# A change to a kernel

A Trainium2 kernel in raw Bass. Each change is traced through the code before it is run; then its result is given, and at the end why.

## The inputs

From the reference program:

~~~python
kernel_name = 'mk_gnn_ffn_d1_gnn_r32_958f5f'
~~~

The reference program's inputs, by name, type and shape:

~~~text
x: float32 [3125, 256]
src: int32 [50000]
dst: int32 [50000]
edge_attr_5: float32 [50000, 5]
node_type_19: int32 [3125]
L0_gnn_Wk: float32 [19, 256, 192]
L0_gnn_bk: float32 [19, 192]
L0_gnn_Wq: float32 [19, 256, 192]
L0_gnn_bq: float32 [19, 192]
L0_gnn_Wv: float32 [19, 256, 192]
L0_gnn_bv: float32 [19, 192]
L0_gnn_Wa: float32 [19, 512, 256]
L0_gnn_ba: float32 [19, 256]
L0_gnn_gamma: float32 [19, 256]
L0_gnn_beta: float32 [19, 256]
L0_gnn_w_time: float32 [32]
L0_gnn_b_time: float32 [32]
L0_ffn_gate_w: float32 [256, 16]
L0_ffn_gate_b: float32 [16]
L0_ffn_w1: float32 [16, 256, 512]
L0_ffn_b1: float32 [16, 512]
L0_ffn_w2: float32 [16, 512, 256]
L0_ffn_b2: float32 [16, 256]
L0_ffn_gamma: float32 [256]
L0_ffn_beta: float32 [256]
~~~

## The kernel

This version passes the check below. Parts that the changes do not touch are left out, as marked.

~~~python
from contextlib import ExitStack
import concourse.bass as bass
from concourse import mybir
P = 128
F32 = mybir.dt.float32
BF16 = mybir.dt.bfloat16
I32 = mybir.dt.int32
ALU = mybir.AluOpType
ACT = mybir.ActivationFunctionType
AX_X = mybir.AxisListType.X
RMAX = bass.bass_isa.ReduceOp.max
NODES = 3125
EDGES = 50000
TILES = -(-NODES // P)
TYPES = 19
IN = 256
KC = IN // P
PROJ = 192
TD = 32
HEADS = 4
DK = 56
HD = HEADS * DK
HEAD_SCALE = 1.0 / 56.0 ** 0.5
EPS = 1e-5
WCOLS = 2 * PROJ + DK
ROW = 2 * HD
# ... lines 27 to 29 left out
EC = 400
HG = 20
C = 4
BLOCKS = 2 * TILES
WIN = 8
WCOL = WIN * C
GMAX = -(-(2 * EDGES // C + BLOCKS + 4 * WIN) // 16) * 16
UNITS = EC // 4
PAD_SLOT = 1.3e7
ROUND = 1.5 * 2.0 ** 23
# ... lines 40 to 46 stand in the diff
EW = KC * FF + FC * IN + FC
class Chain:
    def __init__(self, eng, sem):
        self.eng, self.sem, self.base, self.n = eng, sem, 0, 0
# ... lines 51 to 58 stand in the diff
    def at(self, base):
        self.base, self.n = base, 0
def build(nc, cst, ids, attr, x, types, Wk, Wv, Wq, bk, bv, bq, Wa, ba, gb, wt, bt,
          gate_w, gate_b, ew, b2, fgb, out):
    with ExitStack() as ctx:
        def sb(name, shape, dt=F32):
# ... lines 65 to 76 stand in the diff
        fills_i = sb("fills_i", [P, 4], I32)
# ... lines 78 to 91 stand in the diff
            def __init__(self, at=0):
                self.at = at
            def take(self, *shape, dt=F32):
                n = 1
                for s in shape:
                    n *= s
                words = n if dt != BF16 else (n + 1) // 2
                v = arena[:, self.at:self.at + words]
                self.at += words
                assert self.at <= ARENA, self.at
                if dt != F32:
                    v = v.bitcast(dt)
                if len(shape) == 2:
                    v = v.rearrange("p (a b) -> p a b", a=shape[0])
                elif len(shape) == 3:
                    v = v.rearrange("p (a b c) -> p a b c", a=shape[0], b=shape[1])
                elif len(shape) == 4:
                    v = v.rearrange("p (a b c d) -> p a b c d", a=shape[0], b=shape[1], c=shape[2])
                return v
        bank = [ctx.enter_context(nc.psum_tensor(f"bank{i}", [P, 512], F32)) for i in range(8)]
        s1 = Arena()
        ids_i = s1.take(2, EC, dt=I32)
        tmp_i = s1.take(2, EC, dt=I32)
        idf = s1.take(2, EC)
# ... lines 116 to 122 stand in the diff
        identb = s1.take(P, dt=BF16)
        lohs = s1.take(2, 4, 2, dt=BF16)
        oht = s1.take(2, 4, P)
        junk = s1.take(4, P)
        ohhf = s1.take(4, TILES)
        selp = s1.take(4, 2, TILES)
        selv = s1.take(4, 2)
        rank = s1.take(4)
        rtot = s1.take(4)
        rank_i = s1.take(4, dt=I32)
        quad_i = s1.take(4, dt=I32)
        quad = s1.take(4)
# ... lines 135 to 141 stand in the diff
        maxdeg = s1.take(TILES)
        chunks_i = s1.take(TILES, dt=I32)
        chunks = s1.take(TILES)
        startf = s1.take(BLOCKS + 1)
        fillf = s1.take(4)
        at_hist = s1.at
# ... lines 148 to 156 left out
        bq_rest = s2.take(PROJ - DK)
        xt = s2.take(KC, P)
        xtile = s2.take(2, IN)
        oh_type = s2.take(P)
        kvt = s2.take(ROW)
# ... lines 162 to 184 stand in the diff
        at_b = s4.at
        w_low = s4.take(TYPES, IN)
        xm4 = arena[:, at_b:at_b + TYPES * IN].rearrange("p (t k n) -> p t k n", t=TYPES, k=KC)
        b_out = s4.take(IN)
# ... lines 189 to 213 left out
        gb16 = s5.take(EXPERTS)
        b2_sb = s5.take(IN)
        gt_sb = s5.take(P)
        gstat = s5.take(EXPERTS)
# ... lines 218 to 230 stand in the diff
        def chunk_range(eng, b):
            lo = eng.value_load(start_i[0:1, bass.ds(b, 1)], min_val=0, max_val=GMAX - 64)
            hi = eng.value_load(start_i[0:1, bass.ds(b + 1, 1)], min_val=1, max_val=GMAX - 48)
            return lo, hi
        def chunk_total(eng):
            return eng.value_load(start_i[0:1, BLOCKS:BLOCKS + 1], min_val=BLOCKS, max_val=GMAX - 48)
        def flat(ap):
            return ap.rearrange("p o n -> p (o n)")
        @block.sync
        def _(sp):
            sp.dma_start(con[:, :], cst).then_inc(S["s_con"], 16)
# ... lines 242 to 245 left out
            for k in range(2):
                sp.dma_start(kv[0:1, HD * k:HD * k + HD], zero[0:1, 0:HD]).then_inc(S["s_kvz"], 16)
            for l in range(2):
                sp.wait_ge(S["s_start"], l + 1)
                lo = sp.value_load(fills_i[0:1, 2 * l:2 * l + 1], min_val=0, max_val=GMAX // 16 - 1)
                hi = sp.value_load(fills_i[0:1, 2 * l + 1:2 * l + 2], min_val=1, max_val=GMAX // 16)
                with sp.Fori(lo, hi, 1) as i:
                    sp.dma_start(ell_fill[bass.ds(i, 1), :, :].rearrange("o p w -> (o p) w"),
                                 zero[:, :]).then_inc(S["s_fill"], 16)
            sp.wait_ge(S["s_slot"], 2 * UNITS)
            sp.wait_ge(s_sc[0], 64 * UNITS)
            sp.wait_ge(s_sc[1], 64 * UNITS)
            for k in range(KC):
                sp.dma_start(w_kvq[:, k, :, 0:PROJ], Wk[:, k, :, :]).then_inc(S["s_w"], 16)
                sp.dma_start(w_kvq[:, k, :, PROJ:2 * PROJ], Wv[:, k, :, :]).then_inc(S["s_w"], 16)
                sp.dma_start(w_kvq[:, k, :, 2 * PROJ:WCOLS], Wq[:, k, :, 0:DK]).then_inc(S["s_w"], 16)
                sp.dma_start(q_rest[:, k, :, :], Wq[:, k, :, DK:PROJ]).then_inc(S["s_w"], 16)
            sp.dma_start(b_kvq[0:TYPES, 0:PROJ], bk).then_inc(S["s_w"], 16)
            sp.dma_start(b_kvq[0:TYPES, PROJ:2 * PROJ], bv).then_inc(S["s_w"], 16)
            sp.dma_start(b_kvq[0:TYPES, 2 * PROJ:WCOLS], bq[:, 0:DK]).then_inc(S["s_w"], 16)
            sp.dma_start(bq_rest[0:TYPES, :], bq[:, DK:PROJ]).then_inc(S["s_w"], 16)
            sp.dma_start(typrow_i, types.to_broadcast([P, TILES * P])).then_inc(S["s_typ"], 16)
            with sp.Fori(0, TILES, 1) as t:
                row = sp.snap(t * P + 1)
                sp.wait_ge(S["s_kout"], 3 * t + 3)
                sp.dma_start(kv[bass.ds(row, P), :], kvt).then_inc(S["s_kvw"], 16)
            sp.wait_ge(S["s_kvw"], 16 * TILES)
            total = chunk_total(sp)
            sp.dma_start(wtb[:, 0, :], wt.to_broadcast([P, TD])).then_inc(S["s_wt"], 16)
            sp.dma_start(wtb[:, 1, :], bt.to_broadcast([P, TD])).then_inc(S["s_wt"], 16)
# ... lines 276 to 297 stand in the diff
                    sp.wait_ge(S["s_w4m"], 1)
                sp.dma_start(w_low, Wa[:, KC + k, :, :]).then_inc(s_w4[k], 16)
            sp.dma_start(b_out[0:TYPES, :], ba).then_inc(S["s_gb"], 16)
            sp.dma_start(gb_sb[0:TYPES, :], gb).then_inc(S["s_gb"], 16)
            sp.dma_start(typrow4_i, types.to_broadcast([P, TILES * P])).then_inc(S["s_typ4"], 16)
# ... lines 303 to 308 left out
            sp.dma_start(fgb_sb, fgb.to_broadcast([P, 2 * IN])).then_inc(S["s_w5"], 16)
# ... lines 310 to 323 left out
        def _(pool):
            pool.memset(dummy[:, :], 0.0).then_inc(S["s_hold"], 1)
            def hold(n):
                pool.wait_ge(S["s_hold"], n)
                pool.tensor_tensor(dummy[:, 0:1], dummy[:, 1:2], dummy[:, 2:3], ALU.add).then_inc(S["s_hold"], 1)
            for l in range(2):
# ... lines 330 to 332 left out
                hi = pool.value_load(fills_i[0:1, 2 * l + 1:2 * l + 2], min_val=1, max_val=GMAX // 16)
                pool.wait_ge(S["s_fill"], 16 * hi)
                hold(1 + l * (UNITS + 1))
                with pool.Fori(0, UNITS // 2, 1) as i:
                    for b in range(2):
                        pool.wait_ge(S["s_slot"], 2 * i + b + 1 + l * UNITS)
                        hold(2 * i + b + 2 + l * (UNITS + 1))
                        for c in range(4):
                            pool.indirect_dma_start(
                                out=ell, out_offset=bass.IndirectOffsetOnAxis(ap=slot[:, b, c:c + 1], axis=0),
                                in_=stage[:, b, c, :], in_offset=None, bounds_check=GMAX * C * P - 1,
                                oob_is_err=False).then_inc(s_sc[b], 16)
            total = chunk_total(pool)
# ... lines 346 to 371 stand in the diff
            act.wait_ge(S["s_attr"], 16)
            for l in range(2):
                for k, src in enumerate((0, 1 + l, 2 - l)):
                    act.activation(pay[:, l, :, 1 + k:2 + k], attr_sb[:, :, src:src + 1], ACT.Ln, bias=1.0)\
# ... lines 376 to 386 left out
            def typed_in(t, first=False):
# ... lines 388 to 390 left out
                act.copy(xt, bank[2][:, 0:IN].rearrange("p (k n) -> p k n", k=KC)).then_inc(S["s_xt"], 1)
            def kv_out(t, first=False):
                act.wait_ge(S["s_kmm"], TYPES * (t + 1))
                if not first:
                    act.wait_ge(S["s_kvw"], 16 * t)
                act.copy(kvt[:, 0:PROJ], bank[3][:, 0:PROJ]).then_inc(S["s_kout"], 1)
                act.copy(kvt[:, HD:HD + PROJ], bank[3][:, PROJ:2 * PROJ]).then_inc(S["s_kout"], 1)
                act.copy(flat(qs[:, bass.ds(t, 1), :]), bank[3][:, 2 * PROJ:WCOLS]).then_inc(S["s_kout"], 1)
            typed_in(0, True)
            typed_in(1)
            kv_out(0, True)
            with act.Fori(1, TILES - 1, 1) as t:
# ... lines 403 to 429 stand in the diff
                    act.wait_ge(S["s_m4"], TYPES * t)
                act.copy(xt4, bank[2][:, 0:IN].rearrange("p (k n) -> p k n", k=KC)).then_inc(S["s_xt4"], 1)
            typed_in4(0, True)
            with act.Fori(1, TILES, 1) as t:
# ... lines 434 to 437 left out
            def turned5(t, b):
                act.wait_ge(S["s_tp5"], t + 1)
                src = bank[b][:, 0:IN].rearrange("p (k n) -> p k n", k=KC)
                act.copy(tt5[:, b, :, :], src)
                act.copy(xn2t[:, :, bass.ds(t * P, P)], src).then_inc(S["s_t5"], 1)
# ... lines 443 to 447 left out
            act.activation(top[:, 3, :], top[:, 2, :], ACT.Exp).then_inc(S["s_e5d"], 1)
            with act.Fori(0, TILES, 1) as t:
                act.wait_ge(S["s_gtp"], t + 1)
                act.copy(gt_sb[0:EXPERTS, :], bank[2][0:EXPERTS, 0:P]).then_inc(S["s_gt"], 1)
            def relu(e, b, gi, first=False):
                it = (2 * e + b) * NG + gi
                hb = (b * NG + gi) % 2
                for f in range(FC):
                    for hh in range(2):
# ... lines 457 to 459 left out
                        act.activation(ht[:, hb, f, hh * HALF:(hh + 1) * HALF], bank[2 * (f % 2) + hh][:, 0:HALF],
                                       ACT.Relu, bias=wexp[:, b, EW - FC + f:EW - FC + f + 1]).then_inc(S["s_relu"], 1)
# ... lines 462 to 471 left out
        def _(pe):
            def counts(n, b, l, first=False):
# ... lines 474 to 476 left out
                for c in range(HG):
                    last = pe.matmul(bank[b][:, c * TILES:(c + 1) * TILES], ohl[:, b, c, :],
                                     ohh[:, b, c, 0:TILES], start=True, stop=True)
                last.then_inc(S["s_hps"], 1)
            def places(i, b, l):
# ... lines 482 to 486 left out
                for c in range(4):
                    pe.matmul(bank[4 + b][:, c * P:(c + 1) * P], lohs[:, b, c, 0:1].to_broadcast([P, P]),
                              identb, start=True, stop=False)
                    last = pe.matmul(bank[4 + b][:, c * P:(c + 1) * P], lohs[:, b, c, 1:2].to_broadcast([P, P]),
                                     identb, start=False, stop=True)
                last.then_inc(S["s_copy"], 1)
                pe.wait_ge(S["s_oht"], n)
                for c in range(4):
                    pe.matmul(bank[6 + b][:, (2 * c) * TILES:(2 * c + 1) * TILES], oht[:, b, c, :],
                              flat(excl[:, bass.ds((2 * i + b) * 4 + c, 1), :]), start=True, stop=True)
                    last = pe.matmul(bank[6 + b][:, (2 * c + 1) * TILES:(2 * c + 2) * TILES], oht[:, b, c, :],
                                     base, start=True, stop=True)
                last.then_inc(S["s_pg"], 1)
# ... lines 500 to 508 left out
            def turn(t, b, first=False):
# ... lines 510 to 512 left out
                for k in range(KC):
                    last = pe.transpose(bank[2][:, k * P:(k + 1) * P], xtile[:, b, k * P:(k + 1) * P], ident)
                last.then_inc(S["s_tp"], 1)
            def typed(t, first=False):
                pe.wait_ge(S["s_ohty"], t + 1)
# ... lines 518 to 520 left out
                for y in range(TYPES):
                    pe.wait_ge(S["s_mask"], TYPES * t + y + 1)
                    for k in range(KC):
                        last = pe.matmul(bank[3][:, 0:WCOLS], xm[:, y, k, :], w_kvq[:, k, y, :], start=False,
                                         stop=(y == TYPES - 1 and k == KC - 1))
                    last.then_inc(S["s_kmm"], 1)
# ... lines 527 to 529 left out
            with pe.Fori(0, (TILES - 3) // 2, 1) as i:
                for b in range(2):
                    turn(2 * i + b + 2, b)
                    typed(2 * i + b + 1)
# ... lines 534 to 551 stand in the diff
                    pe.wait_ge(S["s_xt4"], t)
                for k in range(KC):
                    last = pe.transpose(bank[2][:, k * P:(k + 1) * P], xtile4[:, b, k * P:(k + 1) * P], ident)
                last.then_inc(S["s_tp4"], 1)
            def typed4(t, first=False):
# ... lines 557 to 560 left out
                for y in range(TYPES):
                    pe.wait_ge(S["s_m4"], TYPES * t + y + 1)
                    for k in range(KC):
                        last = pe.matmul(bank[3][:, 0:IN], xm4[:, y, k, :], w_out[:, k, y, :], start=False,
                                         stop=(y == TYPES - 1 and k == KC - 1))
                    last.then_inc(S["s_mm4"], 1)
# ... lines 567 to 581 left out
            def turn5(t, b):
                pe.wait_ge(S["s_x5"], t + 1)
                for k in range(KC):
                    last = pe.transpose(bank[b][:, k * P:(k + 1) * P], xt5[:, b, k * P:(k + 1) * P], ident)
                last.then_inc(S["s_tp5"], 1)
# ... lines 587 to 605 left out
            def hidden(e, b, gi, first=False):
# ... lines 607 to 609 left out
                for f in range(FC):
                    for hh in range(2):
                        if not first or f > 1:
                            pe.wait_ge(S["s_relu"], it * FC * 2 + f * 2 + hh - 3)
                        for k in range(KC):
                            last = pe.matmul(bank[2 * (f % 2) + hh][:, 0:HALF],
# ... lines 616 to 618 left out
                        last.then_inc(S["s_hp"], 1)
            def outs(e, b, gi, first=False):
# ... lines 621 to 623 left out
                for ti in range(TPG):
# ... lines 625 to 629 left out
                    for f in range(FC):
                        last = pe.matmul(place, ht[:, hb, f, ti * P:(ti + 1) * P],
                                         wexp[:, b, KC * FF + f * IN:KC * FF + (f + 1) * IN],
                                         start=(f == 0), stop=(f == FC - 1))
                    last.then_inc(S["s_op"], 1)
# ... lines 635 to 649 left out
        def _(dve):
            ch = Chain(dve, S["s_dve"])
            dve.memset(zero[:, :], 0.0).then_inc(S["s_zero"], 1)
# ... lines 653 to 657 left out
            ch.mark(dve.tensor_copy(idf, ids_i))
            ch.link(dve.tensor_scalar(tmp_i, ids_i, P - 1, None, ALU.bitwise_and))
            ch.link(dve.tensor_copy(lof, tmp_i))
            ch.mark(dve.tensor_copy(lohb[:, :, :, 0], lof))
            ch.link(dve.tensor_scalar(tmp_i, ids_i, 7, None, ALU.logical_shift_right))
            ch.link(dve.tensor_copy(hif, tmp_i))
# ... lines 664 to 669 stand in the diff
                    dve.wait_ge(S["s_hps"], n - 1 + l * GROUPS)
                at = bass.ds(n * HG, HG)
                dve.tensor_tensor(ohl[:, b, :, :], iota.unsqueeze(1).to_broadcast([P, HG, P]),
                                  lof[:, l, at].unsqueeze(2).to_broadcast([P, HG, P]), ALU.is_equal)
                dve.tensor_tensor(ohh[:, b, :, 0:TILES], iota[:, 0:TILES].unsqueeze(1).to_broadcast([P, HG, TILES]),
                                  hif[:, l, at].unsqueeze(2).to_broadcast([P, HG, TILES]), ALU.is_equal)\
# ... lines 676 to 678 left out
            def slots(u, b, l, first=False):
# ... lines 680 to 682 left out
                dve.tensor_scalar(oht[:, b, :, :], bank[2 + b][:, :].rearrange("p (c n) -> p c n", c=4), pidx, None,
                                  ALU.is_equal).then_inc(S["s_oht"], 1)
                for c in range(4):
                    ins = dve.scalar_tensor_tensor(junk[:, c, :], bank[4 + b][:, c * P:(c + 1) * P],
# ... lines 687 to 707 left out
                if not first:
                    dve.wait_ge(s_sc[b], 64 * ((u + l * UNITS) // 2))
# ... lines 710 to 779 left out
            with dve.Fori(0, TILES, 1) as t:
                dve.bn_stats(flat(stats[:, bass.ds(t, 1), :]), flat(xn[:, bass.ds(t, 1), :])).then_inc(S["s_dvs"], 1)
# ... lines 782 to 793 left out
            def tile_in(t, b, first=False):
# ... lines 795 to 797 left out
                dve.tensor_scalar(xtile[:, b, :], tl, mean[:, bass.ds(t, 1)], rstd[:, bass.ds(t, 1)],
                                  ALU.subtract, ALU.mult).then_inc(S["s_xtile"], 1)
                dve.wait_ge(S["s_xtile"], t + 1)
                dve.tensor_scalar(tl, xtile[:, b, :], 0.0, None, ALU.add).then_inc(S["s_xn"], 1)
            def masks(t, first=False):
                if not first:
                    dve.wait_ge(S["s_kmm"], TYPES * (t - 1) + 1)
                dve.tensor_scalar(oh_type[0:TYPES, :], typrow[0:TYPES, bass.ds(t * P, P)], pidx[0:TYPES, :], None,
                                  ALU.is_equal).then_inc(S["s_ohty"], 1)
# ... lines 807 to 822 left out
            masks(TILES - 1)
            dve.wait_ge(S["s_kvw"], 16 * TILES)
            dve.wait_ge(S["s_xn"], TILES)
# ... lines 826 to 921 stand in the diff
            ch.wait()
            ch.link(dve.reciprocal(inv, inv))
            for k in range(KC):
# ... lines 925 to 929 left out
            def tile_in4(t, b, first=False):
                if not first:
                    dve.wait_ge(S["s_tp4"], t - 1)
                for l in range(2):
                    blk = bass.ds(t + l * TILES, 1)
# ... lines 935 to 937 left out
                c4.wait()
                c4.link(dve.tensor_tensor(xtile4[:, b, 0:HD], part[:, 0, :], part[:, 1, :], ALU.add))
                dve.tensor_tensor(xtile4[:, b, HD:IN], flat(esum[:, bass.ds(t, 1), :]),
                                  flat(esum[:, bass.ds(t + TILES, 1), :]), ALU.add).then_inc(S["s_x4"], 1)
            def one_hot4(t):
                dve.tensor_scalar(oh_type4[0:TYPES, :], typrow4[0:TYPES, bass.ds(t * P, P)], pidx[0:TYPES, :], None,
                                  ALU.is_equal).then_inc(S["s_oht4"], 1)
# ... lines 945 to 955 left out
            def residual4(t):
# ... lines 957 to 960 left out
                dve.bn_stats(flat(stats[:, bass.ds(t, 1), :]), tl).then_inc(S["s_bn"], 1)
# ... lines 962 to 1037 left out
            dve.tensor_tensor(top[:, 2, :], top[:, 1, :], top[:, 0, :], ALU.subtract).then_inc(S["s_e5"], 1)
# ... lines 1039 to 1045 left out
            def bias5(t, first=False):
                if not first:
                    dve.wait_ge(S["s_mo"], t)
                dve.tensor_scalar(gstat, flat(gate[:, bass.ds(t, 1), :]), 0.0, None, ALU.add).then_inc(S["s_gst"], 1)
# ... lines 1050 to 1067 left out
            with dve.Fori(0, TILES, 1) as t:
                dve.bn_stats(flat(stats[:, bass.ds(t, 1), :]), flat(moe[:, bass.ds(t, 1), :])).then_inc(S["s_bn"], 1)
# ... lines 1070 to 1078 left out
def kernel(x, src, dst, edge_attr_5, node_type_19, L0_gnn_Wk, L0_gnn_bk, L0_gnn_Wq, L0_gnn_bq, L0_gnn_Wv, L0_gnn_bv,
           L0_gnn_Wa, L0_gnn_ba, L0_gnn_gamma, L0_gnn_beta, L0_gnn_w_time, L0_gnn_b_time, L0_ffn_gate_w,
           L0_ffn_gate_b, L0_ffn_w1, L0_ffn_b1, L0_ffn_w2, L0_ffn_b2, L0_ffn_gamma, L0_ffn_beta):
    import numpy as np
    import concourse.bacc as bacc
    from concourse import mybir as mb
    from concourse.bass_utils import run_bass_kernel_spmd as run
    def rows_first(a, *shape):
# ... lines 1087 to 1093 stand in the diff
    attr = edge(edge_attr_5, 0).reshape(P, EC, 5)
    pad_n = TILES * P - NODES
    xp = np.concatenate([np.asarray(x), np.zeros((pad_n, IN), f32)])
    types = np.concatenate([np.asarray(node_type_19), np.zeros(pad_n, np.int32)])[None]
    by_type = lambda w: np.asarray(w).reshape(TYPES, -1, P, w.shape[-1]).transpose(2, 1, 0, 3)
    w1 = np.asarray(L0_ffn_w1).reshape(EXPERTS, KC, P, FF).transpose(0, 2, 1, 3).reshape(EXPERTS, P, KC * FF)
    w2 = np.asarray(L0_ffn_w2).reshape(EXPERTS, FC, P, IN).transpose(0, 2, 1, 3).reshape(EXPERTS, P, FC * IN)
    b1 = np.asarray(L0_ffn_b1).reshape(EXPERTS, FC, P).transpose(0, 2, 1)
    ins = dict(
        cst=cst, ids=ids, attr=attr, x=xp, types=types, Wk=by_type(L0_gnn_Wk), Wv=by_type(L0_gnn_Wv),
# ... lines 1104 to 1119 left out
~~~

## The check

Each version is built for the chip and then run in the instruction-level simulator with its race detector on. The run must end, and the outputs must be finite and agree with the reference within bounds. A version can fail by a data race, a semaphore race, a deadlock, NaN or inf, wrong values, a read of memory that it has not written, or a refusal by the build. The simulator fills memory that was never written with NaN and refuses most reads of bytes that still belong to an earlier tile.

## Change 1, to the kernel above

~~~diff
--- before.py
+++ after.py
@@ -40,7 +40,13 @@
 TWO_PI = 6.283185307179586
 PEN = -1e30
 MINIT = -1e20
-PVW = HEADS * (DK + 1) + TD
+SUMW = HEADS * (DK + 1)
+PVW = SUMW + TD
+PAY = 5
+PCOL = 2 * C
+PW = 3 * TD
+AHEAD = WIN // 2 + 2
+RING = 4
 TPG = 5
 NG = TILES // TPG
 HALF = TPG * P // 2
@@ -51,8 +57,8 @@
     def mark(self, ins):
         ins.then_inc(self.sem, 1)
         self.n += 1
-    def wait(self):
-        self.eng.wait_ge(self.sem, self.base + self.n)
+    def wait(self, n=None):
+        self.eng.wait_ge(self.sem, self.base + (self.n if n is None else n))
     def link(self, ins):
         self.mark(ins)
         self.wait()
@@ -65,12 +71,13 @@
             return ctx.enter_context(nc.sbuf_tensor(name, shape, dt))
         def sem(name):
             return ctx.enter_context(nc.semaphore(name))
-        ell = nc.dram_tensor("ell", [GMAX * C * P, 4], F32, kind="Internal").ap()
+        ell = nc.dram_tensor("ell", [GMAX * C * P, PAY], F32, kind="Internal").ap()
         kv = nc.dram_tensor("kv", [TILES * P + 1, ROW], F32, kind="Internal").ap()
         ell_fill = ell.rearrange("(n p r) w -> n p (r w)", p=P, r=16 * C)
         ell_win = ell.rearrange("(n i p c) w -> n p i (c w)", i=WIN, p=P, c=C)
-        con = sb("con", [P, 3 * P + 1])
+        con = sb("con", [P, 3 * P + 1 + 4 * PCOL])
         ident, iota, tri, pidx = con[:, 0:P], con[:, P:2 * P], con[:, 2 * P:3 * P], con[:, 3 * P:3 * P + 1]
+        embsel = con[:, 3 * P + 1:]
         xn = sb("xn", [P, TILES, IN])
         qs = sb("qs", [P, TILES, DK])
         start_i = sb("start_i", [P, BLOCKS + 1], I32)
@@ -78,14 +85,15 @@
         stats = sb("stats", [P, TILES, 6])
         lnv = sb("lnv", [P, 6, TILES])
         mean, rstd = lnv[:, 0, :], lnv[:, 5, :]
-        acc = sb("acc", [P, BLOCKS, HEADS, DK + 1])
-        esum = sb("esum", [P, BLOCKS, TD])
-        zero = sb("zero", [P, 256])
+        acc_all = sb("acc", [P, BLOCKS, PVW])
+        acc = acc_all[:, :, 0:SUMW].rearrange("p b (h d) -> p b h d", h=HEADS)
+        esum = acc_all[:, :, SUMW:PVW]
+        zero = sb("zero", [P, 16 * C * PAY])
         dummy = sb("hold_in", [P, 4])
         init_done = sb("init_done", [P, 1])
         ones = sb("ones", [P, TILES])
         ones_row = sb("ones_row", [1, P])
-        accflat = acc[:, :, :, :].rearrange("p a b c -> p (a b c)")
+        accflat = acc_all[:, :, :].rearrange("p a b -> p (a b)")
         ARENA = 26600
         arena = sb("arena", [P, ARENA])
         class Arena:
@@ -116,7 +124,7 @@
         hif = s1.take(2, EC)
         lohb = s1.take(2, EC, 2, dt=BF16)
         lof = s1.take(2, EC)
-        pay = s1.take(2, EC, 4)
+        pay = s1.take(2, EC, PAY)
         pay_i = pay.bitcast(I32)
         ohl = s1.take(2, HG, P, dt=BF16)
         ohh = s1.take(2, HG, TILES + 1, dt=BF16)
@@ -135,7 +143,7 @@
         padp = s1.take(4)
         slotf = s1.take(4)
         slot = s1.take(2, 4, dt=I32)
-        stage = s1.take(2, 4, 4)
+        stage = s1.take(2, 4, PAY)
         stage_i = stage.bitcast(I32)
         base = s1.take(TILES)
         deg = s1.take(TILES)
@@ -162,23 +170,24 @@
         typrow = accflat[:, 0:TILES * P]
         typrow_i = typrow.bitcast(I32)
         s3 = Arena()
-        payw = s3.take(2 * WCOL, 4)
+        payw = s3.take(RING * WCOL, PAY)
         payw_i = payw.bitcast(I32)
         emb = s3.take(2 * WCOL, 3, TD)
-        rnd = s3.take(WCOL, 3, TD)
-        valid = s3.take(2 * WCOL)
+        piece = s3.take(P)
+        piecet = s3.take(P)
+        rnd = s3.take(2, C * PW)
+        embw = s3.take(PCOL, 3, TD)
+        embb = s3.take(PCOL, 3, TD)
         penal = s3.take(2 * WCOL)
-        idx = [s3.take(C, dt=I32) for _ in range(2)]
-        rows = [s3.take(C, ROW) for _ in range(2)]
+        roundc = s3.take(1)
+        idx = [s3.take(C, dt=I32) for _ in range(4)]
+        rows = s3.take(4 * C, ROW)
         qe = s3.take(C, DK)
         prod = s3.take(C, HEADS, DK)
-        att = s3.take(C, HEADS)
-        cmax = s3.take(HEADS)
-        mrun = s3.take(HEADS)
-        mnew = s3.take(HEADS)
+        att = [s3.take(C + 1, HEADS) for _ in range(2)]
         ex = [s3.take(C + 1, HEADS) for _ in range(2)]
-        pe_ = [s3.take(C + 1, HEADS) for _ in range(2)]
-        pv = [s3.take(C, PVW) for _ in range(2)]
+        pv = [s3.take(C + 1, SUMW) for _ in range(2)]
+        pvh = [v.rearrange("p c (h d) -> p c h d", h=HEADS) for v in pv]
         wtb = s3.take(2, TD)
         s4 = Arena()
         w_out = s4.take(KC, TYPES, IN)
@@ -218,13 +227,14 @@
         fgb_sb = s5.take(2 * IN)
         names = """s_con s_ids s_attr s_x s_wt s_w s_typ s_out s_dve s_ln s_sq s_zero s_oh s_hps s_hcp s_deg s_mdeg
             s_start s_rows s_copy s_oht s_pg s_slot s_hold s_fill s_kvz s_log s_xtile s_tp s_xt s_mask s_kmm s_kout
-            s_kvw s_ohty s_payw s_idx s_gap0 s_gap1 s_ang s_dvw s_emb s_ex s_pe s_pvd s_dv3 s_pa0 s_pa1 s_g0 s_g1
+            s_kvw s_ohty s_payw s_idx s_gap s_ang s_dvw s_emb s_ex s_pe s_pvd s_dv3 s_pa0 s_pa1 s_g0 s_g1 s_g2 s_g3 s_pvc s_ptp s_ptc s_pang s_rnd s_pen
             s_pool3 s_sc0 s_sc1 s_agg s_init s_dvf s_dvs s_xn
             s_last s_w40 s_w41 s_w4m s_gb s_typ4 s_x4 s_tp4 s_xt4 s_m4 s_mm4 s_y4 s_oht4
             s_bn s_xraw s_gbp s_z4 s_x5 s_tp5 s_t5 s_w5 s_gps s_lg s_xn2 s_e5 s_e5d s_gst s_gtp
             s_gt s_b2p s_hp s_relu s_op s_acc5 s_we0 s_we1 s_o5 s_dv4 s_mo""".split()
         S = {n: sem(n) for n in names}
-        s_g, s_gap, s_pa, s_sc = ([S[f"{n}{i}"] for i in range(2)] for n in ("s_g", "s_gap", "s_pa", "s_sc"))
+        s_pa, s_sc = ([S[f"{n}{i}"] for i in range(2)] for n in ("s_pa", "s_sc"))
+        s_g = [S[f"s_g{i}"] for i in range(4)]
         s_we, s_w4 = [S["s_we0"], S["s_we1"]], [S["s_w40"], S["s_w41"]]
         block = ctx.enter_context(nc.Block())
         GROUPS = EC // HG
@@ -276,22 +286,24 @@
             def window(w, at):
                 sp.dma_start(payw[:, at, :].rearrange("p (i c) w -> p i (c w)", c=C),
                              ell_win[w, :, :, :].rearrange("o p i w -> (o p) i w")).then_inc(S["s_payw"], 16)
-            window(slice(0, 1), slice(0, WCOL))
-            sp.wait_ge(S["s_payw"], 16)
-            window(slice(1, 2), slice(WCOL, 2 * WCOL))
-            angles_done, indices_done, loaded = (sp.alloc_register(n) for n in ("ang", "ind", "load"))
-            with sp.Fori(2, (total - 1) // WIN + 2, 1) as w:
-                at, w_at = sp.snap((w % 2) * WCOL), sp.snap(w)
-                sp.reg_mov(angles_done, w - 1)
-                sp.reg_mov(indices_done, WIN * (w - 1))
+            for w in range(RING - 1):
+                if w:
+                    sp.wait_ge(S["s_payw"], 16 * w)
+                window(slice(w, w + 1), slice(w * WCOL, (w + 1) * WCOL))
+            pieces_done, indices_done, loaded = (sp.alloc_register(n) for n in ("pieces", "indices", "loaded"))
+            with sp.Fori(RING - 1, (total - 1) // WIN + 3, 1) as w:
+                at, w_at = sp.snap((w % RING) * WCOL), sp.snap(w)
+                sp.reg_mov(pieces_done, (WIN // 2) * (w - RING + 2))
+                sp.reg_mov(indices_done, WIN * (w - RING + 2))
                 sp.reg_mov(loaded, 16 * w)
-                sp.wait_ge(S["s_ang"], angles_done)
+                sp.wait_ge(S["s_pvc"], pieces_done)
+                sp.wait_ge(S["s_pen"], pieces_done)
                 sp.wait_ge(S["s_idx"], indices_done)
                 sp.wait_ge(S["s_payw"], loaded)
                 window(bass.ds(w_at, 1), bass.ds(at, WCOL))
             sp.wait_ge(S["s_last"], 1)
             sp.wait_ge(S["s_pool3"], 1)
-            sp.wait_ge(S["s_payw"], 16 * ((total + WIN - 1) // WIN + 1))
+            sp.wait_ge(S["s_payw"], 16 * ((total + WIN - 1) // WIN + 2))
             for k in range(KC):
                 sp.dma_start(w_out[:, k, :, :], Wa[:, k, :, :]).then_inc(s_w4[k], 16)
                 if k:
@@ -346,26 +358,29 @@
             pool.wait_ge(S["s_kvw"], 16 * TILES)
             pool.wait_ge(S["s_kvz"], 32)
             HELD = 1 + 2 * (UNITS + 1)
-            def gather(g, b):
+            def gather(g, j):
                 pool.wait_ge(S["s_payw"], 16 * (g // WIN + 1))
-                pool.tensor_copy(idx[b], payw_i[:, bass.ds((g % (2 * WIN)) * C, C), 0:1]
+                pool.tensor_copy(idx[j], payw_i[:, bass.ds((g % (RING * WIN)) * C, C), 0:1]
                                  .rearrange("p c o -> p (c o)")).then_inc(S["s_idx"], 1)
                 pool.wait_ge(S["s_idx"], g + 1)
                 hold(g + HELD)
                 for c in range(C):
                     pool.indirect_dma_start(
-                        out=rows[b][:, c, :], out_offset=None, in_=kv,
-                        in_offset=bass.IndirectOffsetOnAxis(ap=idx[b][:, c:c + 1], axis=0)).then_inc(s_g[b], 16)
-            for b in range(2):
-                gather(b, b)
-            with pool.Fori(1, (total + 1) // 2, 1) as h:
-                for b in range(2):
-                    pool.wait_ge(S["s_pvd"], 2 * h + b - 1)
-                    pool.wait_ge(s_g[b], 16 * C * h)
-                    gather(2 * h + b, b)
-            for b in range(2):
-                pool.wait_ge(s_g[b], 16 * C * ((total + 1) // 2))
-            hold(HELD + 2 * ((total + 1) // 2))
+                        out=rows[:, j * C + c, :], out_offset=None, in_=kv,
+                        in_offset=bass.IndirectOffsetOnAxis(ap=idx[j][:, c:c + 1], axis=0)).then_inc(s_g[j], 16)
+            for j in range(4):
+                if j == 3:
+                    pool.wait_ge(S["s_pvd"], 1)
+                gather(j, j)
+            rounds = (total + 5) // 4
+            with pool.Fori(1, rounds, 1) as h:
+                for j in range(4):
+                    pool.wait_ge(S["s_pvd"], 4 * h + j - 2)
+                    pool.wait_ge(s_g[j], 16 * C * h)
+                    gather(4 * h + j, j)
+            for j in range(4):
+                pool.wait_ge(s_g[j], 16 * C * rounds)
+            hold(HELD + 4 * rounds)
             pool.memset(dummy[:, 3:4], 0.0).then_inc(S["s_pool3"], 1)
         @block.scalar
         def _(act):
@@ -403,27 +418,67 @@
                 typed_in(t + 1)
                 kv_out(t)
             kv_out(TILES - 1)
-            def cosines(w, at):
-                act.wait_ge(S["s_ang"], w + 1)
+            def piece_in(i):
+                act.wait_ge(S["s_payw"], 16 * (i // (WIN // 2) + 1))
+                if not (isinstance(i, int) and i == 0):
+                    act.wait_ge(S["s_ptp"], i)
+                act.copy(piece[:, 0:PCOL * PAY], payw[:, bass.ds((i % (RING * WIN // 2)) * PCOL, PCOL), :]
+                         .rearrange("p c w -> p (c w)")).then_inc(S["s_pvc"], 1)
+            def piece_turned(i):
+                act.wait_ge(S["s_ptp"], i + 1)
+                if not (isinstance(i, int) and i == 0):
+                    act.wait_ge(S["s_pang"], i)
+                act.copy(piecet[0:PCOL * PAY, :], bank[2][0:PCOL * PAY, 0:P]).then_inc(S["s_ptc"], 1)
+            def rounded(i):
+                act.wait_ge(S["s_pang"], i + 1)
+                if not (isinstance(i, int) and i == 0):
+                    act.wait_ge(S["s_ang"], i)
+                act.activation(rnd[:, 0, :], bank[3][:, 0:C * PW], ACT.Identity, bias=roundc)
+                act.activation(rnd[:, 1, :], bank[4][:, 0:C * PW], ACT.Identity, bias=roundc).then_inc(S["s_rnd"], 1)
+            def cosines(w):
+                act.wait_ge(S["s_ang"], (WIN // 2) * (w + 1))
+                at = bass.ds((w % 2) * WCOL, WCOL)
                 act.activation(emb[:, at, :, :], emb[:, at, :, :], ACT.Sin, scale=-TWO_PI).then_inc(S["s_emb"], 1)
-            def attend(g, b):
-                act.wait_ge(s_g[b], 16 * C * (g // 2 + 1))
+            def embed_rows(g, j):
+                act.wait_ge(s_g[j], 16 * C * (g // 4 + 1))
                 act.wait_ge(S["s_emb"], g // WIN + 1)
                 src = emb[:, bass.ds((g % (2 * WIN)) * C, C), 1, :]
                 for k in range(2):
-                    act.copy(rows[b][:, :, HD * k + PROJ:HD * k + HD], src).then_inc(s_gap[b], 1)
-                act.wait_ge(S["s_ex"], g + 1)
-                act.activation(pe_[b], ex[b], ACT.Exp, scale=HEAD_SCALE).then_inc(S["s_pe"], 1)
-            cosines(0, slice(0, WCOL))
-            with act.Fori(0, BLOCKS, 1) as blk:
-                lo, hi = chunk_range(act, blk)
-                with act.Fori(lo, hi, 1) as g:
-                    with act.If(g % 2 == 0):
+                    act.copy(rows[:, j * C:(j + 1) * C, HD * k + PROJ:HD * k + HD], src).then_inc(S["s_gap"], 1)
+            def exponentials(g, b):
+                act.wait_ge(S["s_ex"], g + 2)
+                act.activation(pvh[b][:, :, :, DK], ex[b], ACT.Exp, scale=HEAD_SCALE).then_inc(S["s_pe"], 1)
+            def attend(g, j):
+                exponentials(g, j % 2)
+                embed_rows(g + 2, (j + 2) % 4)
+                if j % 2 == 0:
+                    piece_in(g // 2 + AHEAD + 2)
+                else:
+                    piece_turned(g // 2 + AHEAD + 2)
+                    rounded(g // 2 + AHEAD + 1)
+            act.wait_ge(S["s_init"], 1)
+            for i in range(AHEAD + 2):
+                piece_in(i)
+                piece_turned(i)
+                if i < AHEAD + 1:
+                    rounded(i)
+            cosines(0)
+            embed_rows(0, 0)
+            embed_rows(1, 1)
+            total = chunk_total(act)
+            with act.Fori(0, total, 1) as g:
+                with act.If(g % 2 == 0):
+                    with act.If(g % 4 == 0):
                         attend(g, 0)
                     with act.Else():
+                        attend(g, 2)
+                    with act.If(g % WIN == 2):
+                        cosines((g + 2 * AHEAD) // WIN)
+                with act.Else():
+                    with act.If(g % 4 == 1):
                         attend(g, 1)
-                    with act.If(g % WIN == WIN // 2):
-                        cosines(g // WIN + 1, bass.ds(((g // WIN + 1) % 2) * WCOL, WCOL))
+                    with act.Else():
+                        attend(g, 3)
             def typed_in4(t, first=False):
                 act.wait_ge(S["s_tp4"], t + 1)
                 if not first:
@@ -534,18 +589,41 @@
             turn(TILES - 1, (TILES - 1) % 2)
             typed(TILES - 2)
             typed(TILES - 1)
+            def piece_turn(i):
+                pe.wait_ge(S["s_pvc"], i + 1)
+                if not (isinstance(i, int) and i == 0):
+                    pe.wait_ge(S["s_ptc"], i)
+                pe.transpose(bank[2][:, 0:P], piece, ident).then_inc(S["s_ptp"], 1)
+            def piece_angles(i):
+                pe.wait_ge(S["s_ptc"], i + 1)
+                if not (isinstance(i, int) and i == 0):
+                    pe.wait_ge(S["s_ang"], i)
+                for k in range(2):
+                    last = pe.matmul(bank[3 + k][:, 0:C * PW], piecet[0:PCOL * PAY, :],
+                                     embw[0:PCOL * PAY, k * C:(k + 1) * C, :, :].rearrange("p c k d -> p (c k d)"),
+                                     start=True, stop=True)
+                last.then_inc(S["s_pang"], 1)
             def chunk(g, b):
-                pe.wait_ge(S["s_pvd"], g + 1)
+                pe.wait_ge(S["s_pvd"], g + 2)
                 for c in range(C):
-                    last = pe.matmul(bank[b][:, 0:PVW], ident, pv[b][:, c, :], start=(c == 0), stop=(c == C - 1))
+                    pe.matmul(bank[b][:, 0:SUMW], ident, pv[b][:, c, :], start=(c == 0), stop=(c == C - 1))
+                for c in range(C):
+                    last = pe.matmul(bank[b][:, SUMW:PVW], ident,
+                                     flat(emb[:, bass.ds((g % (2 * WIN)) * C + c, 1), 0, :]),
+                                     start=(c == 0), stop=(c == C - 1))
                 last.then_inc(s_pa[b], 1)
             total = chunk_total(pe)
             pe.wait_ge(S["s_init"], 1)
+            for i in range(AHEAD + 2):
+                piece_turn(i)
+                piece_angles(i)
             with pe.Fori(0, total, 1) as g:
                 with pe.If(g % 2 == 0):
                     chunk(g, 0)
+                    piece_turn(g // 2 + AHEAD + 2)
                 with pe.Else():
                     chunk(g, 1)
+                    piece_angles(g // 2 + AHEAD + 2)
             def turn4(t, b, first=False):
                 pe.wait_ge(S["s_x4"], t + 1)
                 if not first:
@@ -664,6 +742,7 @@
             ch.mark(dve.tensor_scalar(lohb[:, :, :, 1], hif, float(P), None, ALU.mult))
             for l in range(2):
                 ch.mark(dve.tensor_scalar(pay_i[:, l, :, 0], ids_i[:, 1 - l, :], 1.0, None, ALU.add))
+                ch.mark(dve.memset(pay[:, l, :, PAY - 1], 1.0))
             ch.wait()
             def one_hots(n, b, l, first=False):
                 if not first:
@@ -826,96 +905,132 @@
             dve.wait_ge(S["s_wt"], 32)
             ch.mark(dve.memset(acc[:, :, :, :], 0.0))
             ch.mark(dve.memset(esum[:, :, :], 0.0))
-            ch.mark(dve.memset(pe_[1], 1.0))
+            ch.mark(dve.memset(rows[:, 3 * C:4 * C, :], 0.0))
+            ch.mark(dve.memset(roundc, ROUND))
+            ch.mark(dve.memset(piece, 0.0))
+            for b in range(2):
+                ch.mark(dve.memset(pv[b], 0.0))
             ch.mark(dve.tensor_scalar(wtb[:, 1, :], wtb[:, 1, :], TWO_PI / 4, None, ALU.add))
             ch.wait()
-            ch.mark(dve.tensor_scalar(wtb, wtb, 1.0 / TWO_PI, None, ALU.mult))
-            dve.memset(bank[1][:, :], 0.0).then_inc(s_pa[1], 1)
-            dve.wait_ge(s_pa[1], 1)
-            ch.link(dve.memset(mrun, MINIT))
+            for b in range(2):
+                ch.mark(dve.memset(pvh[b][:, C, :, DK], 1.0))
+            ch.link(dve.tensor_scalar(wtb, wtb, 1.0 / TWO_PI, None, ALU.mult))
+            for k, emb_part in enumerate((embw, embb)):
+                sel = (embsel[:, 0:3 * PCOL].rearrange("p (c k) -> p c k", c=PCOL) if k == 0
+                       else embsel[:, 3 * PCOL:4 * PCOL].unsqueeze(2).to_broadcast([P, PCOL, 3]))
+                ch.mark(dve.tensor_tensor(emb_part, sel.unsqueeze(3).to_broadcast([P, PCOL, 3, TD]),
+                                          wtb[:, k, :].unsqueeze(1).unsqueeze(1).to_broadcast([P, PCOL, 3, TD]),
+                                          ALU.mult))
+            ch.wait()
+            ch.link(dve.tensor_tensor(embw, embw, embb, ALU.add))
+            for b in range(2):
+                dve.memset(bank[b][:, :], 0.0).then_inc(s_pa[b], 1)
+                dve.wait_ge(s_pa[b], 1)
+            dve.memset(ex[0], 0.0).then_inc(S["s_ex"], 1)
+            dve.wait_ge(S["s_ex"], 1)
             dve.memset(init_done[:, :], 0.0).then_inc(S["s_init"], 1)
-            def angles(w, at):
-                dve.wait_ge(S["s_payw"], 16 * (w + 1))
-                em = emb[:, at, :, :]
-                shape = [P, WCOL, 3, TD]
-                dve.tensor_scalar(valid[:, at], payw_i[:, at, 0], 0.0, None, ALU.is_gt)
-                dve.tensor_scalar(penal[:, at], payw_i[:, at, 0], 0.0, PEN, ALU.is_equal, ALU.mult)
-                dve.tensor_tensor(em, payw[:, at, 1:4].unsqueeze(3).to_broadcast(shape),
-                                  wtb[:, 0, :].unsqueeze(1).unsqueeze(1).to_broadcast(shape), ALU.mult)\
-                    .then_inc(S["s_dvw"], 1)
-                dve.wait_ge(S["s_dvw"], 3 * w + 1)
-                dve.tensor_tensor(em, em, wtb[:, 1, :].unsqueeze(1).unsqueeze(1).to_broadcast(shape), ALU.add)\
-                    .then_inc(S["s_dvw"], 1)
-                dve.wait_ge(S["s_dvw"], 3 * w + 2)
-                dve.tensor_scalar(rnd, em, ROUND, ROUND, ALU.add, ALU.subtract).then_inc(S["s_dvw"], 1)
-                dve.wait_ge(S["s_dvw"], 3 * w + 3)
-                dve.tensor_tensor(em, rnd, em, ALU.subtract).then_inc(S["s_ang"], 1)
+            def angles(i):
+                at = bass.ds((i % WIN) * PCOL, PCOL)
+                dve.wait_ge(S["s_rnd"], i + 1)
+                if not (isinstance(i, int) and i == 0):
+                    dve.wait_ge(S["s_pen"], i)
+                dve.tensor_scalar(penal[:, at], payw_i[:, bass.ds((i % (RING * WIN // 2)) * PCOL, PCOL), 0], 0.0, PEN,
+                                  ALU.is_equal, ALU.mult).then_inc(S["s_pen"], 1)
+                for k in range(2):
+                    ins = dve.scalar_tensor_tensor(
+                        emb[:, bass.ds((i % WIN) * PCOL + k * C, C), :, :].rearrange("p c k d -> p (c k d)"),
+                        rnd[:, k, :], ROUND, bank[3 + k][:, 0:C * PW], ALU.subtract, ALU.subtract)
+                ins.then_inc(S["s_ang"], 1)
             def fold(prev, b):
-                tot = acc[:, bass.ds(prev, 1), :, :].rearrange("p o h d -> p (o h) d")
-                es = flat(esum[:, bass.ds(prev, 1), :])
-                c3.link(dve.tensor_tensor(tot, tot, pe_[b][:, C, :].unsqueeze(2).to_broadcast([P, HEADS, DK + 1]),
-                                          ALU.mult))
-                c3.mark(dve.tensor_tensor(tot, tot, bank[b][:, 0:PVW - TD].rearrange("p (h d) -> p h d", h=HEADS),
-                                          ALU.add))
-                c3.mark(dve.tensor_tensor(es, es, bank[b][:, PVW - TD:PVW], ALU.add))
-            def chunk(g, b, tile, prev):
+                c3.link(scale(prev, b))
+                c3.mark(add(prev, b))
+            def scale(prev, b):
+                tot = acc_all[:, bass.ds(prev, 1), 0:SUMW].rearrange("p o (h d) -> p (o h) d", h=HEADS)
+                return dve.tensor_tensor(tot, tot, pvh[b][:, C, :, DK].unsqueeze(2).to_broadcast([P, HEADS, DK + 1]),
+                                         ALU.mult)
+            def add(prev, b):
+                tot = flat(acc_all[:, bass.ds(prev, 1), :])
+                return dve.tensor_tensor(tot, tot, bank[b][:, 0:PVW], ALU.add)
+            def chunk(g, b, own, prev2):
                 at = bass.ds((g % (2 * WIN)) * C, C)
-                own = flat(qs[:, bass.ds(tile, 1), :])
                 dve.wait_ge(S["s_emb"], g // WIN + 1)
-                c3.mark(dve.tensor_scalar(qe[:, :, 0:DK - TD], own[:, 0:DK - TD].unsqueeze(1).to_broadcast([P, C, DK - TD]),
-                                          0.0, None, ALU.add))
-                c3.link(dve.tensor_tensor(qe[:, :, DK - TD:DK], emb[:, at, 2, :],
+                c3.mark(dve.tensor_tensor(qe[:, :, DK - TD:DK], emb[:, at, 2, :],
                                           own[:, DK - TD:DK].unsqueeze(1).to_broadcast([P, C, TD]), ALU.add))
-                dve.wait_ge(s_gap[b], 2 * (g // 2) + 2)
-                keys = rows[b][:, :, 0:HD].rearrange("p c (h d) -> p c h d", h=HEADS)
-                vals = rows[b][:, :, HD:ROW].rearrange("p c (h d) -> p c h d", h=HEADS)
-                c3.link(dve.tensor_tensor(prod, keys, qe.unsqueeze(2).to_broadcast([P, C, HEADS, DK]), ALU.mult))
-                c3.link(dve.tensor_reduce(att, prod, AX_X, ALU.add))
-                c3.link(dve.tensor_tensor(att, att, penal[:, at].unsqueeze(2).to_broadcast([P, C, HEADS]), ALU.add))
-                c3.link(dve.tensor_reduce(cmax, att.rearrange("p c h -> p h c"), AX_X, ALU.max))
-                c3.link(dve.tensor_tensor(mnew, mrun, cmax, ALU.max))
-                c3.mark(dve.tensor_tensor(ex[b][:, 0:C, :], att, mnew.unsqueeze(1).to_broadcast([P, C, HEADS]),
-                                          ALU.subtract))
-                dve.tensor_tensor(ex[b][:, C, :], mrun, mnew, ALU.subtract).then_inc(S["s_ex"], 1)
+                dve.wait_ge(s_pa[b], g // 2 + 1)
+                c3.mark(scale(prev2, b))
+                c3.wait(1)
+                dve.wait_ge(S["s_gap"], 2 * g + 2)
+                keys = rows[:, bass.ds((g % 4) * C, C), 0:HD].rearrange("p c (h d) -> p c h d", h=HEADS)
+                c3.mark(dve.tensor_tensor(prod, keys, qe.unsqueeze(2).to_broadcast([P, C, HEADS, DK]), ALU.mult))
+                c3.wait(2)
+                c3.mark(add(prev2, b))
+                c3.wait(3)
                 dve.wait_ge(S["s_ex"], g + 1)
-                c3.mark(dve.tensor_copy(mrun, mnew))
-                dve.wait_ge(s_pa[1 - b], g // 2 + 1)
-                fold(prev, 1 - b)
+                c3.mark(dve.tensor_reduce(att[b][:, 0:C, :], prod, AX_X, ALU.add))
+                values_before(g, 1 - b)
+                c3.wait(5)
+                c3.mark(dve.tensor_tensor(att[b][:, 0:C, :], att[b][:, 0:C, :],
+                                          penal[:, at].unsqueeze(2).to_broadcast([P, C, HEADS]), ALU.add))
+                if b == 0:
+                    angles(g // 2 + AHEAD)
+                c3.wait(6)
+                c3.link(dve.tensor_reduce(att[1 - b][:, C, :], att[b].rearrange("p c h -> p h c"), AX_X, ALU.max))
+                dve.tensor_tensor(ex[b], att[b], att[1 - b][:, C, :].unsqueeze(1).to_broadcast([P, C + 1, HEADS]),
+                                  ALU.subtract).then_inc(S["s_ex"], 1)
+            def values_before(g, b):
                 dve.wait_ge(S["s_pe"], g + 1)
-                w3 = pv[b][:, :, 0:PVW - TD].rearrange("p c (h d) -> p c h d", h=HEADS)
-                c3.mark(dve.tensor_tensor(w3[:, :, :, 0:DK], vals, pe_[b][:, 0:C, :].unsqueeze(3)
-                                          .to_broadcast([P, C, HEADS, DK]), ALU.mult))
-                c3.mark(dve.tensor_copy(w3[:, :, :, DK], pe_[b][:, 0:C, :]))
-                dve.tensor_tensor(pv[b][:, :, PVW - TD:PVW], emb[:, at, 0, :],
-                                  valid[:, at].unsqueeze(2).to_broadcast([P, C, TD]), ALU.mult).then_inc(S["s_pvd"], 1)
+                vals = rows[:, bass.ds(((g + 3) % 4) * C, C), HD:ROW].rearrange("p c (h d) -> p c h d", h=HEADS)
+                dve.tensor_tensor(pvh[b][:, 0:C, :, 0:DK], vals, pvh[b][:, 0:C, :, DK].unsqueeze(3)
+                                  .to_broadcast([P, C, HEADS, DK]), ALU.mult).then_inc(S["s_pvd"], 1)
             c3 = Chain(dve, S["s_dv3"])
-            PER = 14
+            PER = 7
+            for i in range(AHEAD):
+                angles(i)
+            dve.memset(ex[1], 0.0).then_inc(S["s_pe"], 1)
             total = chunk_total(dve)
-            prev_reg = dve.alloc_register("prev_block")
-            dve.reg_mov(prev_reg, 0)
-            angles(0, slice(0, WCOL))
+            before, before2 = (dve.alloc_register(n) for n in ("block_before", "block_before2"))
+            dve.reg_mov(before, 0)
+            dve.reg_mov(before2, 0)
             with dve.Fori(0, 2, 1) as l:
                 with dve.Fori(0, TILES, 1) as tile:
                     blk = l * TILES + tile
                     lo, hi = chunk_range(dve, blk)
-                    dve.memset(mrun, MINIT).then_inc(S["s_dv3"], 1)
+                    own = flat(qs[:, bass.ds(tile, 1), :])
+                    dve.wait_ge(S["s_ex"], lo + 1)
+                    c3.at(lo * PER + blk * 3)
+                    for b in range(2):
+                        c3.mark(dve.memset(att[b][:, C, :], MINIT))
+                    c3.mark(dve.tensor_scalar(qe[:, :, 0:DK - TD], own[:, 0:DK - TD].unsqueeze(1)
+                                              .to_broadcast([P, C, DK - TD]), 0.0, None, ALU.add))
                     with dve.Fori(lo, hi, 1) as g:
-                        with dve.If(g % WIN == 1):
-                            dve.wait_ge(S["s_pvd"], g)
-                            angles(g // WIN + 1, bass.ds(((g // WIN + 1) % 2) * WCOL, WCOL))
-                        prev = dve.snap(prev_reg, min_val=0, max_val=BLOCKS - 1)
+                        prev2 = dve.snap(before2, min_val=0, max_val=BLOCKS - 1)
                         for b in range(2):
                             with (dve.Else() if b else dve.If(g % 2 == 0)):
-                                c3.at(g * PER + blk + 1)
-                                chunk(g, b, tile, prev)
+                                c3.at(g * PER + (blk + 1) * 3)
+                                chunk(g, b, own, prev2)
                                 assert c3.n == PER, c3.n
-                        dve.reg_mov(prev_reg, blk)
+                        dve.reg_mov(before2, before)
+                        dve.reg_mov(before, blk)
+            prev2 = dve.snap(before2, min_val=0, max_val=BLOCKS - 1)
             for b in range(2):
-                with (dve.Else() if b else dve.If(total % 2 == 1)):
+                with (dve.Else() if b else dve.If(total % 2 == 0)):
+                    c3.at(total * PER + BLOCKS * 3)
                     dve.wait_ge(s_pa[b], total // 2 + 1)
-                    c3.at(total * PER + BLOCKS)
-                    fold(BLOCKS - 1, b)
-            dve.wait_ge(S["s_dv3"], total * PER + BLOCKS + 3)
+                    if b == 0:
+                        angles(total // 2 + AHEAD)
+                    fold(prev2, b)
+                    values_before(total, 1 - b)
+                    dve.wait_ge(s_pa[1 - b], (total + 1) // 2 + 1)
+                    c3.wait()
+                    fold(BLOCKS - 1, 1 - b)
+            dve.memset(ex[1], 0.0).then_inc(S["s_pvd"], 4)
+            dve.wait_ge(S["s_gap"], 2 * total + 4)
+            dve.wait_ge(S["s_emb"], (total + 5) // WIN + 1)
+            dve.wait_ge(S["s_ptp"], (total + 1) // 2 + AHEAD + 2)
+            dve.wait_ge(S["s_pang"], total // 2 + AHEAD + 2)
+            dve.wait_ge(S["s_rnd"], total // 2 + AHEAD + 1)
+            dve.wait_ge(S["s_ang"], total // 2 + AHEAD + 1)
+            dve.wait_ge(S["s_dv3"], total * PER + BLOCKS * 3 + 4)
             dve.wait_ge(S["s_pool3"], 1)
             ch.mark(dve.tensor_scalar(inv, acc[:, :, :, DK], 1e-16, None, ALU.add))
             dve.memset(init_done[:, :], 0.0).then_inc(S["s_last"], 1)
@@ -1087,7 +1202,9 @@
         return a
     f32 = np.float32
     a = np.arange(P)
-    cst = np.concatenate([np.eye(P), np.broadcast_to(a, (P, P)), (a[None, :] < a[:, None]), a[:, None]], 1).astype(f32)
+    r, c, k = a[:, None, None], np.arange(PCOL)[None, :, None], np.arange(3)[None, None, :]
+    emb_sel = np.concatenate([(r == c * PAY + k + 1).reshape(P, -1), (r == c * PAY + PAY - 1).reshape(P, -1)], 1)
+    cst = np.concatenate([np.eye(P), np.broadcast_to(a, (P, P)), (a[None, :] < a[:, None]), a[:, None], emb_sel], 1).astype(f32)
     pad_e = P * EC - EDGES
     edge = lambda v, fill: np.concatenate([np.asarray(v), np.full((pad_e,) + v.shape[1:], fill, np.asarray(v).dtype)])
     ids = np.stack([edge(dst, 4095).reshape(P, EC), edge(src, 4095).reshape(P, EC)], 1)
~~~

### Trace

1. The hunks, in order.
 - Constants: PAY=5, PCOL=8, PW=96, AHEAD=6, RING=4, SUMW=228, PVW=260. `Chain.wait` gains a count.
 - `ell` rows become 5 wide, `con` 417 words, `zero` 320 words; `acc` and `esum` become views of `acc_all`.
 - s1: `pay` and `stage` widen. s3 is relaid: `payw` 128 columns, four row slots, `piece`, `piecet`, `embw`, and `pv` holding the exponentials.
 - Semaphores are added or replaced. SP runs a four-window ring, Pool a four-slot gather.
 - ACT and PE get an angle pipeline through banks 2, 3, 4. DVE is software-pipelined. `cst` gains 32 selector columns.

2. Space. s3 = 640+6144+256+768+1536+64+1+16+7168+224+896+40+40+2280+64 = 20137 words, under ARENA 26600. s1 grows 808 words; its total rests on left-out lines. `acc_all` is 50*260 = 13000 words, equal to 11400+1600. Growth outside the arena is 96 words.

3. Are the selectors correct? `emb_sel` is 8*3+8 = 32 columns. Row c*5+k+1 carries wt/2π and row c*5+4 carries the bias, which the new `memset(pay[:, l, :, PAY - 1], 1.0)` turns on for edges. Pads carry zero, giving angle 0 and sine 0, so the removed `valid` mask is replaced. `piecet` has 40 rows, K=40, output 384 fp32, inside one bank. Column 0 holds integer bits, tiny finite floats multiplied by zero. `scalar_tensor_tensor` has one PSUM tensor input: legal. The result (rnd-ROUND)-x is the old sign.

4. Are new buffers written before reading? `piece`, `pv`, `roundc` and `rows` slot 3 are memset before `s_init`, which ACT and PE await. `embw` is built on DVE after `ch.wait()`. `ex[0]` raises s_ex to 1; `ex[1]` raises s_pe to 1. Chunk 0's `values_before` reads slot (0+3)%4 = 3, zeroed. Pool writes slot 3 only after `s_pvd` 1, so it cannot overwrite that read.

5. Start-up run. ACT pieces 0..7 turn, and 0..6 round. `rounded(6)` awaits s_ang 6, met by DVE `angles(0..5)`. PE `piece_angles(7)` awaits s_ang 7, supplied by chunk 0's `angles(6)`, which awaits s_rnd 7. ACT's `piece_turned(7)` needs s_ptp 8 and s_pang 7, both available before that block. No cycle.

6. Steady run. DVE chunk 1 needs s_gap 4 (pre-loop rows 1) and s_pe 2 (`exponentials(0)`). PE chunk 0 awaits s_pvd 2, which chunk 1 gives, then turns piece 8. ACT attend(1) turns piece 8 and rounds 7; chunk 2's `angles(7)` needs s_rnd 8. PE chunk 1 needs s_pvd 3, incremented in chunk 2 before `angles(7)`, so it does not depend on that angle. Cosines(1) after g=2 needs s_ang 8: 6 pieces plus those of g=0 and g=2. The circle stays open.

7. Can `emb` be overwritten early? At even g, piece g//2+6 reuses chunks g-4 and g-3. DVE has awaited s_pa[b] ≥ g//2+1, meaning PE chunk g-2 finished. The Trainium skill on TensorE states matmuls complete in program order, so g-3 has finished too. ACT's row copies are covered by s_gap 2g+2. `penal` has the same ring and only DVE reads it.

8. Row slots. Gather G overwrites chunk G-4, whose values are read at DVE chunk G-3, giving s_pvd G-2. Pool waits for exactly 4h+j-2. `s_g[j]` reaches 64h before reuse, so two gather rounds never share a count, and idx[j] is free.

9. `payw`. Window w waits for 4(w-2) copied pieces and penalties and 8(w-2) indices, one window stricter than reuse requires. Does this stall? Window 3 is first needed by piece 12 at g=8. s_idx 8 needs gather 7, s_pvd 5, from chunk 4. It closes. At the end, the last `piece_in` needs window count (total-1)//8+3, exactly the number loaded.

10. Banks. Banks 3 and 4: ACT rounds, then DVE after s_rnd, then PE after s_ang. Bank 2: PE and ACT alternate through s_ptp and s_ptc. Banks 0 and 1: DVE adds chunk g-2 before signalling the values that release PE chunk g-1; chunk g itself awaits the next DVE chunk, after `c3.wait(5)`. The second group's `start` clears bits, while the Trainium skill on PSUM says data stays; the first group is already complete.

11. Chain counts. Each block has 3 marks, each chunk 7: query, scale, product, add, reduce, penalty, max. Base is g*7+(blk+1)*3. `c3.wait(2)` separates scale from add, and wait(5) covers add before the next scale. `att[1-b][:, C, :]` receives the new maximum after the earlier ex ended by s_ex g+1. The block memsets wait for s_ex lo+1.

12. Delayed fold. The correction of chunk g-2 is in pvh[b][:, C, :, DK]. ACT overwrites it only after s_ex g+2, past scale. `before2` holds that chunk's block. Chunks 0 and 1 use correction 1 and zero banks.

13. Endings. For even total, s_pa[1] reaches total/2+1, equal to (total+1)//2+1. For odd total, s_pa[0] reaches (total+3)/2, also equal. The angle totals are total//2+7 in both parities because even total adds one. s_gap ends at 2*total+4. s_emb ends at 1+(total+5)//8. s_dv3 ends at total*7+150+4. s_pvd gets 4 more, reaching total+5, while the last gather G ≤ total+4 needs total+2. Slot total+4 reuses slot total, whose ACT copy precedes `exponentials(total-1)`, awaited by s_pe.

14. Is the longer read-ahead filled? Windows now extend up to chunk total+23 instead of total+15. The bounds `GMAX - 48` and `GMAX // 16` leave room for three fill units, but the line computing `fills_i` is left out. The copy into `stage` is left out as well. Neither supports a printed fault.

15. Forecast: every printed handoff closes for early, middle and final trips. The riskiest new access is the in-loop overwrite of `emb` eight pieces later, closed by `dve.wait_ge(s_pa[b], g // 2 + 1)` with s_gap. The remaining doubt is the unseen fill extent and s1 total. A pass is expected.

Verdict before the run: it passes the check (chance of passing: 81 in 100).

### Result

The version passed the check.

## Why change 1 passed

A near version failed with a data race:

~~~text
RaceCondition: Single-core race (core 0)
WRITE(arena) without proper synchronization with prior op READ(arena) which is Activation instruction #2014, but this WRITE is only synchronized with Activation instructions through #2012. The current op is SDMA packets on HWDGE queue of SP (qSPDynamicHW) engines 0,1,2,3,4,5,6,7,8,9,10,11,12,13,14,15 (#117 on engine 0).
Prior Instruction I-1105 : ACT TensorCopy out=[dt.float32@arena_set+15129:[[26600, 128], [448, 4], [1, 32]]] in=[dt.float32@arena_set:R[Activation_tmp_1103][[26600, 128], [96, 4], [1, 32]]]  update:S[s_gap]++1
[cut]
~~~

From that version to this one (the hunks that bear on the fault; 5 others are left out):

~~~diff
--- before.py
+++ after.py
@@ -1016,11 +1017,18 @@
                     c3.at(total * PER + BLOCKS * 3)
                     dve.wait_ge(s_pa[b], total // 2 + 1)
+                    if b == 0:
+                        angles(total // 2 + AHEAD)
                     fold(prev2, b)
-                    c3.wait()
                     values_before(total, 1 - b)
                     dve.wait_ge(s_pa[1 - b], (total + 1) // 2 + 1)
+                    c3.wait()
                     fold(BLOCKS - 1, 1 - b)
-                    c3.wait()
             dve.memset(ex[1], 0.0).then_inc(S["s_pvd"], 4)
+            dve.wait_ge(S["s_gap"], 2 * total + 4)
+            dve.wait_ge(S["s_emb"], (total + 5) // WIN + 1)
+            dve.wait_ge(S["s_ptp"], (total + 1) // 2 + AHEAD + 2)
+            dve.wait_ge(S["s_pang"], total // 2 + AHEAD + 2)
+            dve.wait_ge(S["s_rnd"], total // 2 + AHEAD + 1)
+            dve.wait_ge(S["s_ang"], total // 2 + AHEAD + 1)
             dve.wait_ge(S["s_dv3"], total * PER + BLOCKS * 3 + 4)
             dve.wait_ge(S["s_pool3"], 1)
~~~

The weak place is the hand-back of the arena. `attend` calls `embed_rows(g + 2, ...)`, so the last ACT copies belong to chunks that DVE never processes. The last chunk waits only for s_gap 2*(total-1)+2 = 2*total, while ACT makes 4 + 2*total increments. After `s_last` and `s_pool3`, SP loads `w_out` and more over the same arena.

The near version had no final wait for those copies. Its message names an SP DMA write against an ACT read and prints I-1105, a TensorCopy that updates s_gap. The reported access is that copy's read, whose source in `embed_rows` is `emb`. Its output offset 15129 fits row slot 3, value half, if `piece` took 40 words in the near version, whose layout is not printed: `rows` would then start at 9337, and 9337 + 3*1792 + 416 = 15129. The cut message does not print the DMA's destination; a load of the next phase is likely.

Here `dve.wait_ge(S["s_gap"], 2 * total + 4)` stands before the memset that raises `s_last`, and equals the final count. The waits on s_emb, s_ptp, s_pang, s_rnd and s_ang hold the other read-ahead work in the same way. The deciding rule comes from the message: a write must be synchronized with the earlier read. Some other added lines also reach past these copies: for an even total, `angles(total // 2 + AHEAD)` and the final s_rnd wait need the last `rounded`, which ACT issues after them. The s_gap wait is the one that names the copies themselves, for either parity.

On a chip. No chip run of this version is shown, and a pass in the simulator leaves that open.

The trace in hindsight. The forecast was right, but its reasons only partly reach the deciding place. Step 13 counts "s_gap ends at 2*total+4" correctly, yet never says that this wait keeps the next phase's SP loads off ACT's look-ahead copies. Step 15 names the `emb` overwrite as the riskiest access instead.

One step is false. Step 14 says "chunk total+23 instead of total+15"; the last window index is (total-1)//8+2, so the last chunk is at most total+22, and formerly total+14.

Steps 2 and 14 left the s1 total, the fill extent and the copy into `stage` open because those lines are left out; the pass settles them for the tested inputs in the simulator.

To carry over. When a software pipeline runs ahead of its consumer and a later phase reuses its buffers, compare each engine's final semaphore count, look-ahead trips included, with a wait that precedes the release to that phase.
